# A change to a kernel

A Trainium2 kernel in raw Bass. Each change is traced through the code before it is run; then its result is given, and at the end why.

## The inputs

From the reference program:

~~~python
kernel_name = 'mk_gnn_ffn_d4_gnn_r8_32a928'
~~~

The reference program's inputs, by name, type and shape:

~~~text
x: float32 [256, 768]
src: int32 [4096]
dst: int32 [4096]
edge_type_3: int32 [4096]
L0_gnn_query_embs: float32 [8, 64, 768]
L0_gnn_W_rel1: float32 [3, 768, 768]
L0_gnn_W_root1: float32 [768, 768]
L0_gnn_b1: float32 [768]
L0_gnn_W_rel2: float32 [3, 768, 768]
L0_gnn_W_root2: float32 [768, 768]
L0_gnn_b2: float32 [768]
L0_gnn_Wg: float32 [768, 1536]
L0_gnn_bg: float32 [768]
L0_gnn_Wq: float32 [768, 1536]
L0_gnn_bq: float32 [768]
L0_ffn_g1: float32 [768]
L0_ffn_b1: float32 [768]
L0_ffn_g2: float32 [768]
L0_ffn_b2: float32 [768]
L0_ffn_Wr: float32 [768]
L0_ffn_br: float32 []
L0_ffn_Wq: float32 [768, 768]
L0_ffn_bq: float32 [768]
L0_ffn_Wk: float32 [768, 768]
L0_ffn_bk: float32 [768]
L0_ffn_Wv: float32 [768, 768]
L0_ffn_bv: float32 [768]
L0_ffn_Wo: float32 [768, 768]
L0_ffn_bo: float32 [768]
L0_ffn_Wm: float32 [768, 768]
L0_ffn_bm: float32 [768]
L0_ffn_W1: float32 [768, 384]
L0_ffn_bf1: float32 [384]
L0_ffn_W2: float32 [384, 768]
L0_ffn_bf2: float32 [768]
L1_gnn_W1: float32 [768, 1024]
L1_gnn_a_src1: float32 [4, 256]
L1_gnn_a_dst1: float32 [4, 256]
L1_gnn_b1: float32 [1024]
L1_gnn_g1: float32 [1024]
L1_gnn_be1: float32 [1024]
L1_gnn_Wr1: float32 [768, 1024]
L1_gnn_br1: float32 [1024]
L1_gnn_W2: float32 [1024, 768]
L1_gnn_a_src2: float32 [1, 768]
L1_gnn_a_dst2: float32 [1, 768]
L1_gnn_b2: float32 [768]
L1_gnn_g2: float32 [768]
L1_gnn_be2: float32 [768]
L1_gnn_Wr2: float32 [1024, 768]
L1_gnn_br2: float32 [768]
L1_ffn_Wr: float32 [8, 768]
L1_ffn_Wi: float32 [8, 384, 768]
L1_ffn_bi: float32 [8, 384]
L1_ffn_Wo: float32 [8, 768, 384]
L1_ffn_bo: float32 [8, 768]
L2_gnn_W1: float32 [1024, 768]
L2_gnn_att_src1: float32 [8, 128]
L2_gnn_att_dst1: float32 [8, 128]
L2_gnn_b1: float32 [1024]
L2_gnn_W2: float32 [768, 1024]
L2_gnn_att_src2: float32 [1, 768]
L2_gnn_att_dst2: float32 [1, 768]
L2_gnn_b2: float32 [768]
L2_ffn_gate_w: float32 [8, 768]
L2_ffn_gate_b: float32 [8]
L2_ffn_W1: float32 [8, 768, 768]
L2_ffn_B1: float32 [8, 768]
L2_ffn_W3: float32 [8, 768, 768]
L2_ffn_B3: float32 [8, 768]
L2_ffn_W2: float32 [8, 384, 768]
L2_ffn_B2: float32 [8, 768]
L2_ffn_Ws1: float32 [768, 768]
L2_ffn_Bs1: float32 [768]
L2_ffn_Ws3: float32 [768, 768]
L2_ffn_Bs3: float32 [768]
L2_ffn_Ws2: float32 [384, 768]
L2_ffn_Bs2: float32 [768]
L3_gnn_W: float32 [64, 64]
L3_gnn_attn_l: float32 [1, 12, 64]
L3_gnn_attn_r: float32 [1, 12, 64]
L3_gnn_W_res: float32 [64, 64]
L3_ffn_W_qkv: float32 [2304, 768]
L3_ffn_b_qkv: float32 [2304]
L3_ffn_W_gate: float32 [8, 768]
L3_ffn_b_gate: float32 [8]
L3_ffn_A: float32 [8, 16, 768]
L3_ffn_B_lora: float32 [8, 2304, 16]
L3_ffn_W_proj: float32 [768, 768]
L3_ffn_b_proj: float32 [768]
~~~

## The kernel

This version passes the check below. Parts that the changes do not touch are left out, as marked.

~~~python
from contextlib import ExitStack
import concourse.bass as bass
from concourse import mybir
P = 128
F32 = mybir.dt.float32
BF16 = mybir.dt.bfloat16
FR = mybir.dt.float32r
I32 = mybir.dt.int32
I16 = mybir.dt.int16
ALU = mybir.AluOpType
ACT = mybir.ActivationFunctionType
AX = mybir.AxisListType
N = 256
D = 768
KT = 6
NRAW = 6
TILE = 768
UNIT = 3 * TILE
NPAIR = 4
NROW = 3
BIG = -1.0e30
# ... lines 22 to 42 left out
class Queue:
    def __init__(self, sem):
        self.sem, self.count, self.items = sem, 0, []
    def do(self, fn, *after):
        self.count += 1
        self.items.append((after, fn, self.sem, 1))
        return (self.sem, self.count)
    def quiet(self, fn, *after):
        self.items.append((after, fn, None, 0))
    def dma(self, fn, sem, *after):
        self.items.append((after, fn, sem, 16))
    def emit(self, eng):
        seen = {}
        for after, fn, sem, inc in self.items:
# ... lines 57 to 61 left out
            if sem is not None:
                ins.then_inc(sem, inc)
class Bank:
    def __init__(self, t):
        self.t, self.free = t, ()
class Slot:
    def __init__(self, ap, sem):
        self.ap, self.sem, self.loads, self.free = ap, sem, 0, ()
def build(nc, dr, out, dbg=None):
    ctx = ExitStack()
    with ctx:
        def sb(name, n, dt=F32):
            return ctx.enter_context(nc.sbuf_tensor(name, [P, n], dt))
# ... lines 75 to 78 left out
        ring = [Slot(sb(f"w{i}", UNIT), newsem(f"s_w{i}")) for i in range(NRAW)]
        WH, WL = sb("WH", NPAIR * TILE, FR), sb("WL", NPAIR * TILE, FR)
        rows = [Slot(sb(f"r{i}", 1024), newsem(f"s_r{i}")) for i in range(NROW)]
        X = sb("X", 1536)
        XN = sb("XN", 1536)
        XTt = sb("XT", 1536)
        cp = sb("cp", NCOL)
        Cn = sb("Cn", 512)
        NM = sb("NM", 512)
        C1 = sb("C1", 512)
        NM1 = sb("NM1", 512)
        AhTt = sb("AhT", 1536)
# ... lines 91 to 96 stand in the diff
        s_x, s_c, s_e, s_q, s_f, s_out, s_dbg = (newsem(n) for n in (
            "s_x", "s_c", "s_e", "s_q", "s_f", "s_out", "s_dbg"))
        V, S, G, T, L = Queue(s_v), Queue(s_s), Queue(s_g), Queue(s_t), Queue(None)
        L2 = S
        x3 = X[:, :].rearrange("p (m f) -> p m f", m=2)
        xn3 = XN[:, :].rearrange("p (m f) -> p m f", m=2)
        XT = XTt[:, :].rearrange("p (k n) -> p k n", k=KT)
        AhT = AhTt[:, :].rearrange("p (r k n) -> p r k n", r=3, k=2)
        Cn3, NM3, C13, NM13 = (t[:, :].rearrange("p (m s) -> p m s", m=2) for t in (Cn, NM, C1, NM1))
        def col(name, i=0, n=None):
            a, w = COLS[name]
            return cp[:, a + i:a + i + (w - i if n is None else n)]
        ident = col("ident")
        sm_at = [0]
        def small(n):
            a = sm_at[0]
            sm_at[0] += n
            assert sm_at[0] <= 2560, sm_at[0]
            return SM[:, a:a + n]
        def wk(_at, **kw):
            n = 1
            for v in kw.values():
                n *= v
            names = list(kw)
            v = WK[:, _at:_at + n]
            if len(names) == 1:
                return v
            return v.rearrange("p (%s) -> p %s" % (" ".join(names), " ".join(names)),
                               **{k: kw[k] for k in names[:-1]})
        turn = [0, 0]
        def load(name, index, unit):
            s = ring[turn[0] % NRAW]
            turn[0] += 1
            src = dr[name] if index is None else dr[name][index]
            w = min(UNIT, src.shape[1] - unit * UNIT)
            src = src[:, unit * UNIT:unit * UNIT + w]
            L.dma(lambda e, s=s, src=src, w=w: e.dma_start(s.ap[:, 0:w], src), s.sem, *s.free)
            s.loads += 1
            s.tok = (s.sem, 16 * s.loads)
# ... lines 136 to 140 left out
        class Stream:
            def __init__(self, names, split=True, after=(), low=None):
                self.todo, self.tiles, self.at, self.split, self.after = [], [], 0, split, tuple(after)
                self.unit, self.low = None, low or V
                npair[0] += npair[0] % 2
                for name, index in names:
                    n = dr[name].shape[-1] // TILE
                    self.todo += [(name, index, j, n) for j in range(n)]
            def make(self):
                name, index, j, n = self.todo[len(self.tiles)]
                if j % 3 == 0:
                    self.unit = load(name, index, j // 3)
                u, o = self.unit, (j % 3) * TILE
                t = Tile()
                t.unit, t.last, t.raw, t.tok = u, j % 3 == 2 or j == n - 1, u.ap[:, o:o + TILE], u.tok
                if self.split:
                    i = npair[0] % NPAIR
                    npair[0] += 1
                    t.pair = i
                    h, l = WH[:, i * TILE:(i + 1) * TILE], WL[:, i * TILE:(i + 1) * TILE]
                    a = S.do(lambda e: e.activation(h, t.raw, ACT.Copy), u.tok, *pairs_free[i], *self.after)
                    a = self.low.do(lambda e: e.tensor_tensor(l, t.raw, h, ALU.subtract), a)
                    t.h, t.l, t.tok = h, l, a
                    if t.last:
                        u.free = (a,)
                self.tiles.append(t)
            def get(self, n=1):
                if self.split:
                    while len(self.tiles) < min(len(self.todo), self.at + NPAIR):
                        self.make()
                else:
                    while len(self.tiles) < self.at + n:
                        self.make()
                r = self.tiles[self.at:self.at + n]
                self.at += n
                return r
            def prime(self):
                if self.split:
                    while len(self.tiles) < min(len(self.todo), NPAIR - 1):
                        self.make()
            def done(self, tiles, tok):
                for t in tiles:
                    if self.split:
                        pairs_free[t.pair] = (tok,)
                    elif t.last:
                        t.unit.free = (tok,)
        def parts(w_is_left, wh, wl, x):
            if wl is None:
                return [(wh, x)] if w_is_left else [(x, wh)]
            xh, xl = x
            if w_is_left:
                return [(wh, xh), (wh, xl), (wl, xh)]
            return [(xh, wh), (xh, wl), (xl, wh)]
        def gemm_T(st, nf, kt, xs, after, evac):
            toks = []
            for f in range(nf):
                (t,) = st.get()
                b = bank()
                n = 256
                pr_ = []
                for k in range(kt):
                    if st.split:
                        pr_ += parts(True, t.h[:, k * P:(k + 1) * P], t.l[:, k * P:(k + 1) * P], xs(k))
                        n = xs(k)[0].shape[-1]
                    else:
                        pr_ += parts(True, t.raw[:, k * P:(k + 1) * P], None, xs(k))
                        n = xs(k).shape[-1]
                tk = mm(b, b.t[:, 0:n], pr_, [t.tok, *after])
                st.done([t], tk)
                r = evac(f, b.t[:, 0:n], tk)
                b.free = (r,)
                toks.append(r)
            return toks, tk
        def gemm_N(st, kt, xs, after, evac, nn=768, extra=None, more=None):
# ... lines 215 to 217 left out
            for c in range(0, nn, step):
# ... lines 219 to 221 left out
                for m in range(2):
# ... lines 223 to 226 left out
                    pr_ = []
                    for k in range(kt):
# ... lines 229 to 232 left out
                        ms = slice(m * P, (m + 1) * P)
                        i = tl[0].pair
                        wh = view(WH[:, i * TILE:(i + len(tl)) * TILE])
                        wl = view(WL[:, i * TILE:(i + len(tl)) * TILE])
# ... lines 237 to 241 left out
                    if h + w == 512 or last:
                        c0 = c - h
# ... lines 244 to 248 left out
        def load_row(name, width, parts=None):
            s = rows[turn[1] % NROW]
            turn[1] += 1
            if parts is None:
                L.dma(lambda e, s=s: e.dma_start(s.ap[:, 0:width], dr[name].partition_broadcast(P)), s.sem, *s.free)
            else:
                L.dma(lambda e, s=s: e.dma_start(s.ap[0:parts, 0:width], dr[name]), s.sem, *s.free)
            s.loads += 1
            s.tok = (s.sem, 16 * s.loads)
            return s
        bt = [0]
        def bank():
            b = banks[bt[0] % 8]
            bt[0] += 1
            return b
        def mm(b, o, pairs, after, first=True, last=True):
            n = len(pairs)
            tok = None
            for i, pr_ in enumerate(pairs):
                l, r = pr_[0], pr_[1]
                a = tuple(after) + tuple(b.free) if i == 0 else ()
                a += tuple(pr_[2:])
                fn = lambda e, l=l, r=r, st=(i == 0 and first), sp=(i == n - 1 and last): e.matmul(
                    o, l, r, start=st, stop=sp, skip_group_check=not (first and last))
                if i == n - 1:
                    tok = T.do(fn, *a)
                else:
                    T.quiet(fn, *a)
            return tok
# ... lines 278 to 281 left out
        def copy(o, i, *after):
            ev[0] += 1
            if ev[0] % 2:
                return S.do(lambda e: e.activation(o, i, ACT.Copy), *after)
            return V.do(lambda e: e.tensor_copy(o, i), *after)
        def act(o, i, f, *after, bias=0.0, scale=1.0, accum=None):
            kw = dict(bias=bias, scale=scale)
            if accum is not None:
                kw["accum_out"] = accum
            return S.do(lambda e: e.activation(o, i, f, **kw), *after)
        def tt(o, a, b, op, *after, q=None):
            return (q or V).do(lambda e: e.tensor_tensor(o, a, b, op), *after)
        def ts(o, a, s1, s2, op0, op1, *after, q=None):
            if op1 is None:
                return (q or V).do(lambda e: e.tensor_scalar(o, a, s1, None, op0), *after)
            return (q or V).do(lambda e: e.tensor_scalar(o, a, s1, s2, op0, op1), *after)
        def stt(o, a, s, b, op0, op1, *after):
            return V.do(lambda e: e.scalar_tensor_tensor(out=o, in0=a, scalar=s, in1=b, op0=op0, op1=op1), *after)
        def red(o, a, op, *after, negate=None):
# ... lines 301 to 307 stand in the diff
            sts = [small(12), small(12)]
            for m in range(2):
                for c in range(2):
                    t = V.do(lambda e, m=m, c=c: e.bn_stats(
                        sts[m][:, 6 * c:6 * c + 6], src[:, m, c * half:(c + 1) * half]), *per_tile(after, m))
# ... lines 313 to 321 stand in the diff
            bs = [bank() for _ in range(kt // 2)]
            for m in range(2):
                for k in range(kt):
                    b, h = bs[k // 2], (k % 2) * 256
                    t = tr(b, b.t[:, h + m * P:h + (m + 1) * P], src[:, m, k * P:(k + 1) * P], per_tile(after, m))
                    if m and k % 2:
                        b.tok = t
            toks = []
            for k in range(0, kt, 2):
                b = bs[k // 2]
                if evac2 is not None:
                    r = evac2(k, b.t[:, :].rearrange("p (k n) -> p k n", k=2), b.tok)
                    b.free = (r,)
                    toks.append(r)
                elif evac is not None:
                    r = [evac(k + h, b.t[:, h * 256:h * 256 + 256], b.tok) for h in range(2)]
                    b.free = tuple(r)
                    toks += r
                else:
                    t = copy(dst[:, k:k + 2, :], b.t[:, :].rearrange("p (k n) -> p k n", k=2), b.tok, *dst_free)
                    b.free = (t,)
                    toks += [t, t]
            return toks
        def lin_node(lhs, after, w, wtok, n, evac, extra=None):
            toks, t = [], None
            for m in range(2):
                for c0 in range(0, n, 512):
                    c1 = min(n, c0 + 512)
                    b = bank()
                    o = b.t[:, 0:c1 - c0]
                    pairs = [(l[:, m * P:(m + 1) * P], r[:, c0:c1]) for l, r in zip(lhs, w)]
                    if extra is not None:
                        pairs.append(extra(m, c0, c1))
                    t = mm(b, o, pairs, tuple(after) + tuple(wtok))
                    r = evac(m, c0, c1, o, t)
                    b.free = (r,)
                    toks.append(r)
            return toks, t
        def lin_T(w, f, rhs, after, n=256):
            b = bank()
            o = b.t[:, 0:n]
# ... lines 363 to 368 stand in the diff
        def to_split(k, p, t, *after):
            return split(XSv[:, 0, k, :], XSv[:, 1, k, :], p, t, *after)
        def xs_split(k):
            return XSv[:, 0, k, :], XSv[:, 1, k, :]
        def pair(lt, *more):
            return ([lt[0], *more], [lt[1], *more])
        def tiles(v, k):
            return [v[:, i, :] for i in range(k)]
        MARKS.append(("adj", len(T.items)))
        ei = wk(16640, a=96).bitcast(I32)
        L.dma(lambda e: e.dma_start(ei, dr["edges"]), s_e)
        L.dma(lambda e: e.dma_start(x3, dr["x"].rearrange("(m p) f -> p m f", p=P)), s_x)
        L.dma(lambda e: e.dma_start(cp[:, :], dr["cols"]), s_c)
        ctok = (s_c, 16)
        qT = wk(0, k=6, n=512)
        L.dma(lambda e: e.dma_start(wk(0, n=3072), dr["queries"]), s_q)
        lt = ln(x3, xn3, D, [(s_x, 16), ctok])
        xtt = to_T(xn3, KT, XT, pair(lt, ctok))
        qh, ql = (v[:, :].rearrange("p (k n) -> p k n", k=6) for v in (AS, XS))
        sq = Stream([("Wgq", None)], after=[(s_q, 16)], low=G)
# ... lines 389 to 401 left out
        for c in range(NEDGE_T):
# ... lines 403 to 405 left out
            for j in range(6):
                fn = lambda e, j=j, u=u, c=c: e.matmul(
# ... lines 408 to 442 left out
        nmt = ts(NM[:, :], Cn[:, :], 0.0, BIG, ALU.is_equal, ALU.mult, ctot)
# ... lines 444 to 446 left out
        c1t = ts(NM1[:, :], C1[:, :], 0.0, BIG, ALU.is_equal, ALU.mult, t)
# ... lines 448 to 651 left out
        xt = to_nodes(r, lambda c, p, t: tt(x3[:, :, c], x3[:, :, c], p, ALU.add, t))
        ndbg = [0]
        dbg_after = []
        def snapshot(toks):
            if dbg is None:
                return []
            i = ndbg[0]
            ndbg[0] += 1
            L.dma(lambda e: e.dma_start(dbg[i].rearrange("(m p) f -> p m f", p=P), x3), s_dbg, *toks)
            return [(s_dbg, 16 * ndbg[0])]
        xt = list(xt) + snapshot(xt)
# ... lines 663 to 720 left out
        st = Stream([("f0Wq", None), ("f0Wk", None), ("f0Wv", None)], after=xt)
        st.prime()
        lt = ln(x3, xn3, D, xt)
# ... lines 724 to 727 left out
            def f(k, p, t):
                t = act(nT[:, k, :], p, ACT.Identity, t, bias=col(be, k, 1), scale=col(g, k, 1))
                nt.append(t)
                split(XSv[:, 0, k, :], XSv[:, 1, k, :], nT[:, k, :], t)
                return t
            return f
        nt = []
        to_T(HN, KT, nT, pair(lt2), evac=affine_split("f0g1", "f0b1"))
        ns = (V.sem, V.count)
# ... lines 737 to 740 left out
        zb.free = (srt,)
        qA, kA = wk(3072, k=6, n=256), wk(4608, k=6, n=256)
        vA = wk(6144, m=2, f=768)
        qk, _ = gemm_T(st, 6, 6, xs_split, [ns], lambda f, p, t: act(
            qA[:, f, :], p, ACT.Identity, t, bias=col("f0bq", f, 1)))
# ... lines 746 to 750 left out
        b.free = (t,)
# ... lines 752 to 765 left out
        a, _ = gemm_T(st, 6, 6, xs_split, [ns], lambda f, p, t: act(
            kA[:, f, :], p, ACT.Identity, t, bias=col("f0bk", f, 1)))
# ... lines 768 to 775 left out
        b.free = (mrt,)
# ... lines 777 to 781 left out
        b.free = (mtt,)
        rb = load_row("f0bv", 768)
        vt, vlast = gemm_N(st, 6, xs_split, [ns],
                           lambda m, c0, c1, p, t: tt(vA[:, m, c0:c1], p, rb.ap[:, c0:c1], ALU.add, t, rb.tok))
        rb.free = tuple(vt)
# ... lines 787 to 811 left out
        st = Stream([("f0Wom", None), ("f0W12", None)])
        rb = load_row("f0bom", 768, parts=2)
        hx = wk(0, m=2, f=768)
        toks = []
        ob = {}
        for c in range(0, 768, 256):
# ... lines 818 to 821 left out
            for part in range(2):
                if part:
                    to = st.get(2)
                src = (lambda k: xs_split(k)) if part == 0 else (lambda k: (GSv[:, 0, k, :], GSv[:, 1, k, :]))
                i = to[0].pair
                wh = WH[:, i * TILE:(i + 2) * TILE].rearrange("p (t k c) -> p t k c", t=2, k=6)
                wl = WL[:, i * TILE:(i + 2) * TILE].rearrange("p (t k c) -> p t k c", t=2, k=6)
                for m in range(2):
                    b = ob[m]
                    pr_ = []
                    for k in range(6):
                        x = src(k)
                        ms = slice(m * P, (m + 1) * P)
# ... lines 835 to 839 left out
                    for q, pp in enumerate(pr_):
                        fn = lambda e, pp=pp, o=o, a=(part == 0 and q == 0), z=(part == 1 and q == n - 1): e.matmul(
                            o, pp[0], pp[1], start=a, stop=z, skip_group_check=True)
                        aft = [*pp[2:]]
# ... lines 844 to 849 left out
                    if part and (h + 256 == 512 or c == 512):
                        c0 = c - h
# ... lines 852 to 855 left out
        rb.free = (t,)
        ot = toks
        lt = ln(hx, xn3, D, ot)
        nt = []
        to_T(xn3, KT, nT, pair(lt, t), evac=affine_split("f0g2", "f0b2"))
        ns = (V.sem, V.count)
        gtmp = wk(3072, k=3, n=256)
        GH = [GS[:, 1536 * i:1536 * (i + 1)].rearrange("p (a k n) -> p a k n", a=2, k=3) for i in range(2)]
        def gelu_split(i, bias, *free):
            def f(k, p, t):
                t = act(gtmp[:, k, :], p, ACT.Gelu, t, bias=bias(k))
                return split(GH[i][:, 0, k, :], GH[i][:, 1, k, :], gtmp[:, k, :], t, *free)
            return f
        gt, _ = gemm_T(st, 3, 6, xs_split, [ns], gelu_split(0, lambda k: col("f0bf1", k, 1)))
        rb = load_row("f0bf2", 768)
        t = tt(x3, x3, hx, ALU.add, *ot)
        t = tt(x3, x3, rb.ap[:, 0:768].unsqueeze(1).broadcast_to((P, 2, 768)), ALU.add, t, rb.tok)
        rb.free = (t,)
        xt, t = gemm_N(st, 3, lambda k: (GH[0][:, 0, k, :], GH[0][:, 1, k, :]), gt, lambda m, c0, c1, p, tk, t=t: tt(
            x3[:, m, c0:c1], x3[:, m, c0:c1], p, ALU.add, tk, t))
# ... lines 876 to 893 stand in the diff
                    t = tt(t4, x4, r4, ALU.mult, *after, row.tok, *([t] if t else []))
                    t = red(a[:, m, :], t4, ALU.add, t)
# ... lines 896 to 904 stand in the diff
            mx = small(2 * H).rearrange("p (m h) -> p m h", m=2)
            for h0 in range(0, H, 2):
                h1 = min(H, h0 + 2)
                b = bank()
                for h in range(h0, h1):
                    for k in range(2):
                        t = tr(b, b.t[:, (h - h0) * 256 + k * P:(h - h0) * 256 + (k + 1) * P],
                               asr[:, k, h:h + 1].broadcast_to((P, P)), (ast, adt))
                for h in range(h0, h1):
                    for m in range(2):
                        r = ttr(E[:, m, h, :], b.t[:, (h - h0) * 256:(h - h0 + 1) * 256], NMm[:, m, :], ALU.add,
                                ALU.max, 3.0 * BIG, mx[:, m, h:h + 1], t, *cmt)
                b.free = (r,)
            if during is not None:
                during()
            b1, b2, den = (small(2 * H).rearrange("p (m h) -> p m h", m=2) for _ in range(3))
            t = tt(mx, mx, ads, ALU.add, r)
            t = stt(mx, mx, 0.2, mx, ALU.mult, ALU.max, t)
            t2 = stt(b2, ads, 0.2, mx, ALU.mult, ALU.subtract, t)
# ... lines 924 to 927 left out
            toks = []
# ... lines 929 to 948 left out
            def agg(h):
# ... lines 950 to 955 left out
                for m in range(2):
                    for c0 in range(0, C, 512):
                        c1 = min(C, c0 + 512)
# ... lines 959 to 964 left out
                        if j == per - 1 or h == H - 1:
                            q = o_evac(m, h - j, h + 1, c0, c1, b.t[:, 0:j * C + c1 - c0], den[:, m, :], (t, dt))
                            b.free = (q,)
                            toks.append(q)
                pfree[h % 3] = (t,)
            for h in range(H + 2):
                if h < H:
                    soft(h)
                if 1 <= h < H + 1:
                    turn_p(h - 1)
                if h >= 2:
                    agg(h - 2)
            return toks, t
        def scale_evac(dst, C):
            def f(m, h0, h1, c0, c1, p, den, toks):
                if c1 - c0 < C:
                    return V.do(lambda e: e.tensor_scalar(dst[:, m, c0:c1], p, den[:, h0:h0 + 1], None, ALU.mult),
                                *toks)
                n = h1 - h0
                return tt(dst[:, m, h0 * C:h1 * C].rearrange("p (h c) -> p h c", h=n),
# ... lines 985 to 1013 stand in the diff
                o += [ups[i], downs[i - 1]]
            return o + [downs[n - 1]]
        def to_XS(lt, keep=False):
            def evac2(k, p, t):
                if keep:
                    r = copy(XT[:, k:k + 2, :], p, t)
                    split(XSv[:, 0, k:k + 2, :], XSv[:, 1, k:k + 2, :], XT[:, k:k + 2, :], r)
                    return r
                return split(XSv[:, 0, k:k + 2, :], XSv[:, 1, k:k + 2, :], p, t)
            r = to_T(xn3, KT, XT, pair(lt), evac2=evac2)
            return [*r, (V.sem, V.count)]
        MARKS.append(("L1gnn", len(T.items)))
# ... lines 1026 to 1078 stand in the diff
            q = small(2 * n * n).rearrange("p (m e j) -> p m e j", m=2, e=n)
            sel = small(2 * n).rearrange("p (m e) -> p m e", m=2)
            for m in range(2):
                vj = val[:, m, :].unsqueeze(1).broadcast_to((P, n, n))
                ve = val[:, m, :].unsqueeze(2).broadcast_to((P, n, n))
                a = tt(q[:, m, :, :], vj, ve, ALU.is_equal, t)
                a = tt(q[:, m, :, :], q[:, m, :, :], lt8[:, 0:n, 0:n], ALU.mult, a)
                b = tt(g[:, m, :, :], vj, ve, ALU.is_gt, t)
                b = tt(g[:, m, :, :], g[:, m, :, :], q[:, m, :, :], ALU.add, a, b)
                b = red(sel[:, m, :], g[:, m, :, :], ALU.add, b)
            return sel, ts(sel, sel, 2.0, None, ALU.is_lt, None, b)
        def gate_logits(wname, xT, xtt):
            b = bank()
            wvw = col(wname).rearrange("p (k e) -> p k e", k=6)
            for m in range(2):
                t = mm(b, b.t[:, 8 * m:8 * m + 8],
                       [(xT[:, k, m * P:(m + 1) * P], wvw[:, k, :]) for k in range(6)], xtt)
# ... lines 1096 to 1115 left out
        st = Stream(ups_downs(8, [("f1Wi", e) for e in range(8)], [("f1Wo", e) for e in range(8)]), after=xt)
        st.prime()
        lt = ln(x3, xn3, D, xt)
        xtt = to_XS(lt, keep=True)
# ... lines 1120 to 1122 left out
        b.free = (t,)
# ... lines 1124 to 1128 left out
        xt = [None] * 4
        def biases(comb, n, row):
            cT, cTt = comb_T(comb, n, cbt, 0)
            rb = load_row(row, 768, parts=n)
# ... lines 1133 to 1141 left out
        def down(gt, comb, e, gi):
            idx = [0]
            def evac(m, c0, c1, p, t):
                i = 2 * m + (1 if c0 else 0)
                xv = x3[:, m, c0:c1]
                xt[i] = stt(xv, p, comb[:, m, e:e + 1], xv, ALU.mult, ALU.add, t, xt[i], cbt) if comb is not None \
                    else tt(xv, xv, p, ALU.add, t, xt[i])
                return xt[i]
            G_ = GH[gi]
            _, t = gemm_N(st, 3, lambda k: (G_[:, 0, k, :], G_[:, 1, k, :]), gt, evac)
            gfree[gi] = (t,)
        for e in range(8):
            gt, _ = gemm_T(st, 3, 6, xs_split, xtt, gelu_split(e % 2, lambda k, e=e: col("f1bi", e * 3 + k, 1),
# ... lines 1155 to 1157 left out
            if pend:
                down(*pend.pop())
            pend.append((gt, comb, e, e % 2))
        down(*pend.pop())
        xt0 = list(xt) + snapshot(xt)
        MARKS.append(("L2gnn", len(T.items)))
        st = Stream([("g2W1", None)], after=xt0)
        st.prime()
        lt = ln(x3, xn3, D, xt0)
# ... lines 1167 to 1190 stand in the diff
            tl += [("f2Ws1", None), ("f2Ws3", None)] if e == 8 else [("f2W1", e)]
            if e:
                tl.append(("f2W2", e - 1))
            if e < 8:
                tl.append(("f2W3", e))
            else:
                tl[-3:] = [("f2Ws1", None), ("f2W2", 7), ("f2Ws3", None)]
        st = Stream(tl + [("f2Ws2", None)], after=xt0)
        st.prime()
        lt = ln(x3, xn3, D, xt0)
        xtt = to_XS(lt, keep=True)
        b, z, t = gate_logits("f2gw", XT, xtt)
        sc = small(16).rearrange("p (m e) -> p m e", m=2)
        t = V.do(lambda e, z=z: e.tensor_copy(sc, z), t)
        b.free = (t,)
        sm, t = softmax8(sc, t)
        t = norm8(sc, sc, sm, t)
        sg = small(16).rearrange("p (m e) -> p m e", m=2)
        t = tt(sg, sc, col("f2gb").unsqueeze(1).broadcast_to((P, 2, 8)), ALU.add, t)
        gs = small(8).rearrange("p (m g) -> p m g", m=2)
        t = red(gs, sg.rearrange("p m (g a) -> p m g a", a=2), ALU.add, t)
        keep, t = top2(gs, 4, t)
# ... lines 1213 to 1226 left out
        for e in range(9):
# ... lines 1228 to 1230 left out
            H = hb[i]
            r1, _ = gemm_T(st, 6, 6, xs_split, xtt, lambda f, p, t: act(
# ... lines 1233 to 1235 left out
            r3, _ = gemm_T(st, 6, 6, xs_split, [], lambda f, p, t: stt(
# ... lines 1237 to 1250 left out
        xt = list(xt) + snapshot(xt)
# ... lines 1252 to 1256 left out
        lt = ln(x3, xn3, D, xt)
        xtt = to_T(xn3, KT, XT, pair(lt))
# ... lines 1259 to 1263 left out
        for m in range(2):
            for k in range(6):
                if k % 2 == 0:
                    b = bank()
                h = (k % 2) * 256
                t = mm(b, b.t[:, h:h + 256], [(XT[:, k, m * P:(m + 1) * P], BD)], [*xtt, ctok])
                if k % 2:
                    pv = b.t[:, :].rearrange("p (k a n) -> p k a n", k=2, a=2)
                    c0 = (k - 1) * P
                    fo = ft[:, m, c0:c0 + 256].rearrange("p (k n) -> p k n", k=2)
                    ro = res[:, m, c0:c0 + 256].rearrange("p (k n) -> p k n", k=2)
                    t1 = act(fo, pv[:, :, 0, :], ACT.Copy, t, *xt[:4])
                    t2 = V.do(lambda e, ro=ro, pv=pv: e.tensor_copy(ro, pv[:, :, 1, :]), t, t1, *xt[:4])
                    b.free = (t1, t2)
                    ftt.append(t1)
                    rtt.append(t2)
        rs, rd = load_row("g3al", 768), load_row("g3ar", 768)
# ... lines 1281 to 1288 stand in the diff
        st.prime()
        lt = ln(x3, xn3, D, xt)
        xtt = to_XS(lt, keep=True)
        b, z, t = gate_logits("f3gw", XT, xtt)
        pr = small(16).rearrange("p (m e) -> p m e", m=2)
        t = tt(pr, z, col("f3gb").unsqueeze(1).broadcast_to((P, 2, 8)), ALU.add, t)
        b.free = (t,)
        sm, t = softmax8(pr, t)
        t = norm8(pr, pr, sm, t)
        sel, t = top2(pr, 8, t)
        t = tt(pr, pr, sel, ALU.mult, t)
        t = ts(pr, pr, 2.0, None, ALU.mult, None, t)
        A6 = [LA[:, k * P:(k + 1) * P] for k in range(6)]
        ad = wk(0, m=2, f=128)
        adt = []
        for m in range(2):
            b = bank()
            t2 = mm(b, b.t[:, 0:P], [(XT[:, k, m * P:(m + 1) * P], A6[k]) for k in range(6)], [*xtt, ltok])
# ... lines 1307 to 1314 left out
        bs = [bank() for _ in range(3)]
        for f in range(6):
            (w,) = st.get()
            b, h = bs[f // 2], (f % 2) * 256
            pr_ = [x for k in range(6) for x in parts(True, w.h[:, k * P:(k + 1) * P], w.l[:, k * P:(k + 1) * P],
                                                      xs_split(k))]
            for q, pp in enumerate(pr_):
                fn = lambda e, pp=pp, b=b, h=h, a=(q == 0 and f % 2 == 0): e.matmul(
# ... lines 1323 to 1334 left out
        b.free = (adTt,)
# ... lines 1336 to 1346 left out
        for f in range(6):
            (w,) = st.get()
            b = bank()
            pr_ = [x for k in range(6) for x in parts(True, w.h[:, k * P:(k + 1) * P], w.l[:, k * P:(k + 1) * P],
# ... lines 1351 to 1356 left out
        rb = load_row("f3bv", 768)
# ... lines 1358 to 1360 left out
        rb.free = tuple(vt)
        ctt = attention(qA, kA, vA, [*qk, *vt], 5120, lambda k, p, t: to_split(k, p, t, vlast))
        rb = load_row("f3bp", 768)
        t = tt(x3, x3, bcast2(rb, 768), ALU.add, rb.tok, *lt)
        xt, t = gemm_N(st, 6, xs_split, ctt, lambda m, c0, c1, p, tk, t=t: tt(
# ... lines 1366 to 1368 left out
        L.quiet(lambda e: e.wait_ge(s_out, 16))
        if dbg is not None:
            L.quiet(lambda e: e.wait_ge(s_dbg, 16 * ndbg[0]))
# ... lines 1372 to 1374 left out
        def _(e):
            L.emit(e)
        @block.scalar
        def _(e):
            S.emit(e)
        @block.vector
        def _(e):
            V.emit(e)
        @block.gpsimd
        def _(e):
            G.emit(e)
        @block.tensor
        def _(e):
            T.emit(e)
def _lay(i):
    import numpy as np
    def W(w):
        k, n = w.shape
        return w.reshape(k // P, P, n).transpose(1, 0, 2).reshape(P, -1)
    def T6(w):
        k, n = w.shape
        return w.reshape(k // P, P, n // P, P).transpose(1, 2, 0, 3).reshape(P, -1)
    def T3(w):
# ... lines 1398 to 1404 stand in the diff
    def C(v):
        return np.asarray(v).reshape(-1, P).T
    def wide(v):
        v = np.asarray(v).reshape(-1)
        return np.broadcast_to(v, (P, v.size))
    a = {}
    i = {k: np.asarray(v) for k, v in i.items()}
    a["x"] = i["x"]
    a["edges"] = np.concatenate([i[k].reshape(P, NEDGE_T) for k in ("src", "dst", "edge_type_3")], 1)
    a["queries"] = W(i["L0_gnn_query_embs"].reshape(512, D).T)
    for n in ("1", "2"):
        a["Wrel" + n] = np.stack([T6(w) for w in i["L0_gnn_W_rel" + n]])
# ... lines 1417 to 1422 left out
    a["f0W12"] = np.concatenate([T6(i["L0_ffn_W1"]), T3(i["L0_ffn_W2"])], 1)
# ... lines 1424 to 1479 left out
def kernel(**inputs):
# ... lines 1481 to 1484 left out
    dr = {k: nc.dram_tensor(k + "_in", v.shape, mybir.dt.from_np(v.dtype), kind="ExternalInput").ap()
# ... lines 1486 to 1491 left out
~~~

## The check

Each version is built for the chip and then run in the instruction-level simulator with its race detector on. The run must end, and the outputs must be finite and agree with the reference within bounds. A version can fail by a data race, a semaphore race, a deadlock, NaN or inf, wrong values, a read of memory that it has not written, or a refusal by the build. The simulator fills memory that was never written with NaN and refuses most reads of bytes that still belong to an earlier tile.

## Change 1, to the kernel above

~~~diff
--- before.py
+++ after.py
@@ -91,6 +91,8 @@
         SM = sb("SM", 2560)
         with nc.sbuf_tensor("pad", [P, 8192], F32), nc.sbuf_tensor("AS", [P, 3072], FR) as AS, \
                 nc.sbuf_tensor("XS", [P, 3072], FR) as XS, nc.sbuf_tensor("GS", [P, 3072], FR) as GS:
+            pass
+        with nc.sbuf_tensor("pad8", [P, 13312], F32), nc.sbuf_tensor("HS", [P, 4096], FR) as HS:
             pass
         WK = sb("WK", 17408)
         s_v, s_s, s_g, s_t = newsem("s_v"), newsem("s_s"), newsem("s_g"), newsem("s_t")
@@ -301,7 +303,15 @@
             if negate:
                 return V.do(lambda e: e.tensor_reduce(o, a, AX.X, op, negate=True), *after)
             return V.do(lambda e: e.tensor_reduce(o, a, AX.X, op), *after)
+        tiny = small(1)
+        tinyt = (V.do(lambda e: e.memset(tiny, 1.0)),)
         def ln(src, dst, F, after, dst_free=()):
+            ag, rs, t = ln_stats(src, F, after)
+            return [V.do(lambda e, m=m: e.tensor_scalar(
+                dst[:, m, 0:F], src[:, m, 0:F], ag[:, m, 0:1], rs[:, m:m + 1], ALU.subtract, ALU.mult), t, *dst_free)
+                for m in range(2)]
+        def ln_stats(src, F, after):
+            act(tiny, tiny, ACT.Sqrt, *tinyt)
             half = F // 2
             ag = small(4).rearrange("p (m a) -> p m a", m=2)
             rs = small(2)
@@ -313,9 +323,7 @@
                 t = V.do(lambda e, m=m: e.bn_aggr(ag[:, m, :], sts[m]), t)
             t = act(rs, ag[:, :, 1], ACT.Sqrt, t, bias=col("eps"))
             t = V.do(lambda e: e.reciprocal(rs, rs), t)
-            return [V.do(lambda e, m=m: e.tensor_scalar(
-                dst[:, m, 0:F], src[:, m, 0:F], ag[:, m, 0:1], rs[:, m:m + 1], ALU.subtract, ALU.mult), t, *dst_free)
-                for m in range(2)]
+            return ag, rs, t
         def per_tile(after, m):
             return after[m] if isinstance(after, tuple) else after
         def to_T(src, kt, dst, after, evac=None, dst_free=(), evac2=None):
@@ -363,6 +371,7 @@
             t = mm(b, o, [(l[:, f * P:(f + 1) * P], r) for l, r in zip(w, rhs)], after)
             return b, o, t
         ASv, XSv, GSv = (v[:, :].rearrange("p (a k n) -> p a k n", a=2, k=6) for v in (AS, XS, GS))
+        HSv = HS[:, :].rearrange("p (a k n) -> p a k n", a=2, k=8)
         def split(h, l, src, *after, low=None):
             a = S.do(lambda e: e.activation(h, src, ACT.Copy), *after)
             return (low or V).do(lambda e: e.tensor_tensor(l, src, h, ALU.subtract), a)
@@ -876,18 +885,22 @@
         xt = list(xt) + snapshot(xt)
         def ttr(o, a, b, op0, op1, init, acc, *after):
             return V.do(lambda e: e.tensor_tensor_reduce(o, a, b, 1.0, init, op0, op1, acc), *after)
-        def head_dots(xl, H, C, row_s, row_d, after, tmp):
+        def head_dots(xl, H, C, row_s, row_d, after, tmp, ready):
             res = []
             t = None
+            if ready is not None:
+                ab = [small(2 * H).rearrange("p (m h) -> p m h", m=2) for _ in range(2)]
+                for h in range(H):
+                    for m in range(2):
+                        for a, row in zip(ab, (row_s, row_d)):
+                            i, n = (2 * h + m) * C % 3072, h * C
+                            t = ttr(tmp[:, i:i + C], xl[:, m, n:n + C], row.ap[:, n:n + C], ALU.mult, ALU.add, 0.0,
+                                    a[:, m, h:h + 1], *ready(m, h), row.tok, *after, *([t] if t else []))
+                row_s.free = row_d.free = (t,)
+                return [(a, t) for a in ab]
             for row in (row_s, row_d):
                 a = small(2 * H).rearrange("p (m h) -> p m h", m=2)
                 for m in range(2):
-                    if H <= 8:
-                        for h in range(H):
-                            t = ttr(tmp[:, h * C:(h + 1) * C], xl[:, m, h * C:(h + 1) * C],
-                                    row.ap[:, h * C:(h + 1) * C], ALU.mult, ALU.add, 0.0, a[:, m, h:h + 1],
-                                    *after, row.tok, *([t] if t else []))
-                        continue
                     x4 = xl[:, m, :].rearrange("p (h c) -> p h c", h=H)
                     r4 = row.ap[:, 0:H * C].rearrange("p (h c) -> p h c", h=H)
                     t4 = tmp[:, 0:H * C].rearrange("p (h c) -> p h c", h=H)
@@ -896,9 +909,10 @@
                 row.free = (t,)
                 res.append((a, t))
             return res
-        def gat(H, C, xl, xlt, row_s, row_d, Cm, NMm, cmt, E0, o_evac, free=(), during=None):
+        def gat(H, C, xl, xlt, row_s, row_d, Cm, NMm, cmt, E0, o_evac, free=(), during=None, ready=None):
             tmp = WK[:, E0:E0 + 3072]
-            (asr, ast), (ads, adt) = head_dots(xl, H, C, row_s, row_d, [*xlt, *free], tmp)
+            (asr, ast), (ads, adt) = head_dots(
+                xl, H, C, row_s, row_d, [*(() if ready else xlt), *free], tmp, ready)
             E = wk(E0, m=2, h=H, n=256)
             PT = [wk(E0 + 2 * H * 256 + 512 * i, k=2, n=256) for i in range(3)]
             F = [wk(E0 + 2 * H * 256 + 1536 + 512 * i, m=2, n=256) for i in range(3)]
@@ -985,29 +999,49 @@
                           p.rearrange("p (h c) -> p h c", h=n),
                           den[:, h0:h1].unsqueeze(2).broadcast_to((P, n, C)), ALU.mult, *toks)
             return f
+        def scale_add(dst, src, C, *after):
+            def f(m, h0, h1, c0, c1, p, den, toks):
+                for h in range(h0, h1):
+                    a = h * C + c0
+                    o = (h - h0) * C
+                    t = stt(dst[:, m, a:a + c1 - c0], p[:, o:o + c1 - c0], den[:, h:h + 1], src(m, slice(a, a + c1 - c0)),
+                            ALU.mult, ALU.add, *toks, *after)
+                return t
+            return f
         def bcast2(row, n):
             return row.ap[:, 0:n].unsqueeze(1).broadcast_to((P, 2, n))
-        def lin8(name, src, after, evac):
+        def lin8(name, after, evac):
+            st = Stream([(name, None)])
             toks = []
             for u in range(3):
-                w = load8(name, u)
-                W = w.ap[:, 0:2048].rearrange("p (k c) -> p k c", k=8)
-                for m in range(2):
-                    b = bank()
-                    t = mm(b, b.t[:, 0:256], [(src[:, k, m * P:(m + 1) * P], W[:, k, :]) for k in range(8)],
-                           [*after, w.tok])
-                    r = evac(m, u * 256, (u + 1) * 256, b.t[:, 0:256], t)
-                    b.free = (r,)
-                    toks.append(r)
-                w.free = (t,)
+                bs = [bank(), bank()]
+                for k in range(8):
+                    j = (8 * u + k) % 3
+                    if j == 0:
+                        (w,) = st.get()
+                    aft = [w.tok] if j == 0 else []
+                    wh, wl = w.h[:, j * 256:(j + 1) * 256], w.l[:, j * 256:(j + 1) * 256]
+                    for m in range(2):
+                        ms = slice(m * P, (m + 1) * P)
+                        pr_ = parts(False, wh, wl, (HSv[:, 0, k, ms], HSv[:, 1, k, ms]))
+                        b = bs[m]
+                        for q, pp in enumerate(pr_):
+                            fn = lambda e, pp=pp, b=b, a=(k == 0 and q == 0), z=(k == 7 and q == 2): e.matmul(
+                                b.t[:, 0:256], pp[0], pp[1], start=a, stop=z)
+                            x = []
+                            if q == 0:
+                                x = aft + (list(b.free) if k == 0 else []) + (list(after[k]) if u == 0 else [])
+                            if q == 2 and (k == 7 or (m == 1 and j == 2)):
+                                t = T.do(fn, *x)
+                            else:
+                                T.quiet(fn, *x)
+                        if k == 7:
+                            r = evac(m, u * 256, (u + 1) * 256, b.t[:, 0:256], t)
+                            b.free = (r,)
+                            toks.append(r)
+                    if j == 2:
+                        st.done([w], t)
             return toks
-        def load8(name, u):
-            s = ring[turn[0] % NRAW]
-            turn[0] += 1
-            L.dma(lambda e: e.dma_start(s.ap[:, 0:2048], dr[name][u]), s.sem, *s.free)
-            s.loads += 1
-            s.tok = (s.sem, 16 * s.loads)
-            return s
         def ups_downs(n, ups, downs):
             o = [ups[0]]
             for i in range(1, n):
@@ -1026,53 +1060,63 @@
         st = Stream([("g1W1", None)], after=xt)
         st.prime()
         lt = ln(x3, xn3, D, xt)
-        xtt = to_XS(lt, keep=True)
+        xtt = to_XS(lt)
         xl = wk(0, m=2, f=1024)
         xlt, _ = gemm_N(st, 6, xs_split, xtt, lambda m, c0, c1, p, t: copy(xl[:, m, c0:c1], p, t), nn=1024)
         rT = wk(2048, k=8, n=256)
         rt = []
         def skip1():
-            a, _ = gemm_T(Stream([("g1Wr1", None)], split=False), 8, 6, lambda k: XT[:, k, :], xtt,
+            a, _ = gemm_T(Stream([("g1Wr1", None)]), 8, 6, xs_split, xtt,
                           lambda f, p, t: act(rT[:, f, :], p, ACT.Identity, t, bias=col("g1br1", f, 1)))
             rt.extend(a)
-        rs, rd = load_row("g1as1", 1024), load_row("g1ad1", 1024)
+        rs, rd, rb = load_row("g1as1", 1024), load_row("g1ad1", 1024), load_row("g1b1", 1024)
         o1 = wk(4096, m=2, f=1024)
-        ot, t = gat(4, 256, xl, xlt, rs, rd, C13, NM13, [c1t], 6144, scale_evac(o1, 256),
-                    during=skip1)
-        rb = load_row("g1b1", 1024)
-        t = tt(o1, o1, bcast2(rb, 1024), ALU.add, *ot, rb.tok)
-        rb.free = (t,)
-        lt = ln(o1, o1, 1024, [t])
+        ot, t = gat(4, 256, xl, xlt, rs, rd, C13, NM13, [c1t], 6144,
+                    scale_add(o1, lambda m, c: rb.ap[:, c], 256, rb.tok), during=skip1,
+                    ready=lambda m, h: [xlt[2 * (h // 2) + m]])
+        rb.free = tuple(ot)
+        lt = ln(o1, o1, 1024, ot)
         h1T = wk(0, k=8, n=256)
-        nt = to_T(o1, 8, h1T, lt, evac=lambda k, p, t: act(
-            h1T[:, k, :], p, ACT.Relu, t, *ot, bias=col("g1be1", k, 1), scale=col("g1g1", k, 1)))
-        h1t = tt(h1T, h1T, rT, ALU.add, *nt, *rt)
+        h1t = []
+        def hidden1(k, p, t):
+            for i in range(2):
+                t = act(h1T[:, k + i, :], p[:, i, :], ACT.Relu, t, *ot, bias=col("g1be1", k + i, 1),
+                        scale=col("g1g1", k + i, 1))
+            a = tt(h1T[:, k:k + 2, :], h1T[:, k:k + 2, :], rT[:, k:k + 2, :], ALU.add, t, *rt)
+            a = split(HSv[:, 0, k:k + 2, :], HSv[:, 1, k:k + 2, :], h1T[:, k:k + 2, :], a, *rt)
+            h1t.extend([[a], [a]])
+            return t
+        to_T(o1, 8, None, lt, evac2=hidden1)
         xl = wk(2048, m=2, f=768)
-        xlt = lin8("g1W2", h1T, [h1t], lambda m, c0, c1, p, t: copy(xl[:, m, c0:c1], p, t))
+        xlt = lin8("g1W2", h1t, lambda m, c0, c1, p, t: copy(xl[:, m, c0:c1], p, t))
         r2 = []
         def skip2():
-            rb = load_row("g1br2", 768)
-            r2t = lin8("g1Wr2", h1T, [h1t], lambda m, c0, c1, p, t: tt(
-                x3[:, m, c0:c1], x3[:, m, c0:c1], p, ALU.add, t, *lt))
-            r2t = tt(x3, x3, bcast2(rb, 768), ALU.add, *r2t, rb.tok)
-            rb.free = (r2t,)
-            r2.append(r2t)
+            rb, rc = load_row("g1br2", 768), load_row("g1be2", 768)
+            t = tt(x3, x3, bcast2(rb, 768), ALU.add, rb.tok, *lt)
+            t = tt(x3, x3, bcast2(rc, 768), ALU.add, rc.tok, t)
+            rb.free = rc.free = (t,)
+            r2.extend(lin8("g1Wr2", h1t, lambda m, c0, c1, p, a: tt(
+                x3[:, m, c0:c1], x3[:, m, c0:c1], p, ALU.add, t, a)))
         rs, rd = load_row("g1as2", 768), load_row("g1ad2", 768)
         o1 = wk(3584, m=2, f=768)
-        ot, t = gat(1, 768, xl, xlt, rs, rd, C13, NM13, [c1t], 6144, scale_evac(o1, 768),
-                    during=skip2)
-        rb = load_row("g1b2", 768)
-        t = tt(o1, o1, bcast2(rb, 768), ALU.add, *ot, rb.tok)
-        rb.free = (t,)
-        lt = ln(o1, o1, 768, [t])
-        rb = load_row("g1g2", 768)
-        t = tt(o1, o1, bcast2(rb, 768), ALU.mult, *lt, rb.tok)
-        rb.free = (t,)
-        rb = load_row("g1be2", 768)
-        t = tt(o1, o1, bcast2(rb, 768), ALU.add, t, rb.tok)
-        rb.free = (t,)
-        t = tt(x3, x3, o1, ALU.add, t, *r2)
-        xt = [t] + snapshot([t])
+        held = {}
+        def late(m, c):
+            return held["b"].ap[:, c]
+        def skip2_and_rows():
+            skip2()
+            held["b"], held["g"] = load_row("g1b2", 768), load_row("g1g2", 768)
+        def last_evac(m, h0, h1, c0, c1, p, den, toks):
+            return scale_add(o1, late, 768, held["b"].tok)(m, h0, h1, c0, c1, p, den, toks)
+        ot, t = gat(1, 768, xl, xlt, rs, rd, C13, NM13, [c1t], 6144, last_evac, during=skip2_and_rows)
+        held["b"].free = tuple(ot)
+        rg = held["g"]
+        ag, rr, t = ln_stats(o1, 768, ot)
+        xt = []
+        for m in range(2):
+            a = stt(o1[:, m, :], o1[:, m, :], ag[:, m, 0:1], rg.ap[:, 0:768], ALU.subtract, ALU.mult, t, rg.tok)
+            xt.append(stt(x3[:, m, :], o1[:, m, :], rr[:, m:m + 1], x3[:, m, :], ALU.mult, ALU.add, a, *r2))
+        rg.free = tuple(xt)
+        xt = xt + snapshot(xt)
         lt8 = col("lt8").rearrange("p (e j) -> p e j", e=8)
         def top2(val, n, t):
             g = small(2 * n * n).rearrange("p (m e j) -> p m e j", m=2, e=n)
@@ -1167,24 +1211,27 @@
         xtt = to_XS(lt)
         xl = wk(0, m=2, f=1024)
         xlt, _ = gemm_N(st, 6, xs_split, xtt, lambda m, c0, c1, p, t: copy(xl[:, m, c0:c1], p, t, *xt0[:4]), nn=1024)
-        rs, rd = load_row("g2as1", 1024), load_row("g2ad1", 1024)
+        rs, rd, rb = load_row("g2as1", 1024), load_row("g2ad1", 1024), load_row("g2b1", 1024)
         o1 = wk(2048, m=2, f=1024)
-        ot, t = gat(8, 128, xl, xlt, rs, rd, Cn3, NM3, [nmt], 6144, scale_evac(o1, 128))
-        rb = load_row("g2b1", 1024)
-        t = tt(o1, o1, bcast2(rb, 1024), ALU.add, *ot, rb.tok)
-        rb.free = (t,)
-        h1T = wk(4096, k=8, n=256)
-        nt = to_T(o1, 8, h1T, [t], evac=lambda k, p, t: act(h1T[:, k, :], p, ACT.Relu, t))
+        ot, t = gat(8, 128, xl, xlt, rs, rd, Cn3, NM3, [nmt], 6144,
+                    scale_add(o1, lambda m, c: rb.ap[:, c], 128, rb.tok),
+                    ready=lambda m, h: [xlt[2 * (h // 4) + m]])
+        rb.free = tuple(ot)
+        h1t = []
+        def hidden2(k, p, t):
+            a = act(HSv[:, 0, k:k + 2, :], p, ACT.Relu, t)
+            a = stt(HSv[:, 1, k:k + 2, :], p, 0.0, HSv[:, 0, k:k + 2, :], ALU.max, ALU.subtract, a)
+            h1t.extend([[a], [a]])
+            return a
+        to_T(o1, 8, None, ot, evac2=hidden2)
         xl = wk(0, m=2, f=768)
-        xlt = lin8("g2W2", h1T, nt, lambda m, c0, c1, p, t: copy(xl[:, m, c0:c1], p, t, *ot))
-        rs, rd = load_row("g2as2", 768), load_row("g2ad2", 768)
-        o1 = wk(2048, m=2, f=768)
-        ot, t = gat(1, 768, xl, xlt, rs, rd, Cn3, NM3, [nmt], 6144, scale_evac(o1, 768))
-        rb = load_row("g2b2", 768)
-        t = tt(o1, o1, bcast2(rb, 768), ALU.add, *ot, rb.tok)
-        rb.free = (t,)
-        t = tt(x3, x3, o1, ALU.add, t)
-        xt0 = [t] + snapshot([t])
+        xlt = lin8("g2W2", h1t, lambda m, c0, c1, p, t: copy(xl[:, m, c0:c1], p, t, *ot))
+        rs, rd, rb = load_row("g2as2", 768), load_row("g2ad2", 768), load_row("g2b2", 768)
+        tx = tt(x3, x3, bcast2(rb, 768), ALU.add, rb.tok, *lt)
+        rb.free = (tx,)
+        xt0, t = gat(1, 768, xl, xlt, rs, rd, Cn3, NM3, [nmt], 6144,
+                     scale_add(x3, lambda m, c: x3[:, m, c], 768, tx))
+        xt0 = list(xt0) + snapshot(xt0)
         MARKS.append(("L2ffn", len(T.items)))
         tl = []
         for e in range(9):
@@ -1281,8 +1328,7 @@
         o1 = wk(3072, m=2, f=768)
         ot, t = gat(12, 64, ft, ftt, rs, rd, Cn3, NM3, [nmt], 4608, scale_evac(o1, 64))
         t = tt(o1, o1, res, ALU.add, *ot, *rtt)
-        t = ts(o1, o1, 0.0, None, ALU.max, None, t)
-        t = tt(x3, x3, o1, ALU.add, t)
+        t = stt(x3, o1, 0.0, x3, ALU.max, ALU.add, t)
         xt = [t] + snapshot([t])
         MARKS.append(("L3ffn", len(T.items)))
         st = Stream([("f3Wqkv", 0), ("f3Wqkv", 1), ("f3Wqkv", 2), ("f3Wp", None)], after=xt)
@@ -1398,7 +1444,7 @@
         k, n = w.shape
         return w.reshape(k // P, P, n // 256, 256).transpose(1, 2, 0, 3).reshape(P, -1)
     def T8(w):
-        return np.stack([W(w[:, c * 256:(c + 1) * 256]) for c in range(3)])
+        return w.reshape(8, P, 3, 256).transpose(1, 2, 0, 3).reshape(P, -1)
     def two(a, b, n):
         a, b = (v.reshape(P, -1, n * TILE) for v in (a, b))
         return np.stack([a, b], 2).reshape(P, -1)
~~~

### Trace

**Step 1. The hunks, in order.**
1. `pad8` and `HS` (4096 float32r words) are placed and closed before `WK`.
2. `tiny`, one word of `SM`; `ln` is split into `ln_stats` plus the normalise, with an extra Sqrt on `tiny`.
3. `HSv`, shape [P, 2, 8, 256].
4. `head_dots` gains `ready`; its `H <= 8` branch goes. `gat` passes `ready`.
5. `scale_add`; `lin8` becomes a split Stream over two banks per `u`; `load8` goes.
6. First GNN: `XT` copy dropped, split `g1Wr1`, bias folded into evacuation, new row order, `hidden1`, fused tail.
7. Second GNN: `hidden2`, aggregation straight into `x3`.
8. Third GNN: one `stt` replaces `ts` and `tt`.
9. `T8` yields a 2-D array.

**Step 2. Where HS lies.** 13312 + 4096 = 17408, exactly the length of `WK`, so HS is WK words 13312 to 17408. By the first block, AS is 8192–11264, XS 11264–14336, GS 14336–17408. HS therefore shares 1024 words with XS and covers GS. No SBUF is added.

Can HS be written while XS is still read? In the first GNN, XS is last read by `skip1`. `split(HSv..., a, *rt)` waits for `rt`, the evacuations of those matmuls. In the second GNN, XS is read only by `gemm_N`; `hidden2` waits for later transposes on the same TensorE queue, and the Trainium skill states for TensorE that matmuls start and complete in program order. Later writers of XS and GH (`to_XS`, `gelu_split`) also wait for TensorE tokens issued after the last HS matmul. Closed.

**Step 3. Does attention scratch reach XS or HS?** First gat, H=4, E0=6144: E to 8192, PT to 9728, F to 11264, where XS begins. This matters because `skip1` now reads XS during that gat. H=8: E to 10240, PT to 11776, F to 13312, where HS begins; XS is dead there. H=1: F ends at 9728, so HS survives for `g1Wr2`. Both boundaries meet exactly without overlap. Lines 929 to 948 are unseen; the printed regions are disjoint.

**Step 4. `tiny`.** `V.do(lambda e: e.memset(tiny, 1.0))` writes it and every Sqrt waits on `tinyt`; sqrt(1) stays 1. Do successive in-place Sqrts race on ScalarE? Each is followed in its `ln_stats` by `act(rs, ...)`, whose higher s_s count `reciprocal` waits for. The normalised output leads through TensorE to later ScalarE evacuations that wait, before the next `ln_stats`. The chain orders them. `SM` grows by one word; its total against 2560 cannot be formed.

**Step 5. `head_dots` with `ready`.** `gemm_N` evacuates when `h + w == 512 or last`, c outer and m inner, so `xlt` is (c0=0,m0), (0,m1), (512,m0), (512,m1). For C=256, h=0 gives index m and h=3 gives 2+m: columns 768–1024 lie in the second half. For C=128, h=4 gives 2+m, column 512. Correct.

`tmp` ends at 2048 words of its 3072. Each `ttr` waits the preceding `t`. Dropping full `xlt` from `after` leaves E protected: transposes wait `ast`, the final dot, which has met all four evacuations. The first `tmp` write waits `xlt[0]`, behind all earlier TensorE work. H=1 takes the multiply-and-reduce branch, with [P,1,768] reduced to [P,1]; its free lists are still set.

**Step 6. `scale_add`.** For C=256 a bank holds two heads: p offsets 0 and 256, destinations h·256. For C=768, chunks 0–512 and 512–768 use o=0. PSUM enters only as `in0`; the scalar and `in1` are SBUF, so the one-PSUM-input rule holds. Is returning only the last token enough for `b.free`? Every VectorE `do` increments s_v, and the Trainium skill gives VectorE a strict FIFO, so the last count covers earlier ones.

**Step 7. `lin8` by hand.** 6144 words give 8 tiles of three 256-word chunks, 24 = 3×8. `T8` puts chunk (u,k) at (8u+k)·256, matching `j`. u=0,k=0: j=0, get tile 0 (tiles 0–3 made). k=2: j=2, the m=1 last product is a `T.do`, then `done`. k=3: get makes tile 4 in tile 0's pair, whose free token exists. u=1,k=7: index 15, j=0; the tile carries into u=2. u=2,k=7: index 23, j=2; both m products carry tokens, the last goes to `done`.

Each accumulation has its own bank: start at k=0,q=0, stop at k=7,q=2. Two groups interleave, but the clear is per bank, so neither disturbs the other. `b.free` is waited at k=0. HS waits appear at u=0 for every k and both m; later u follow on the same queue. The load widths are 2304, 2304, 1536. Whether left-out code still names `load8` is not shown.

**Step 8. `hidden1`.** The Relu waits `*ot` before overwriting xl at 0–2048. The add waits the second Relu and `rt`; the first is earlier on s_s. Returning the Relu token frees the bank correctly, since later work reads only SBUF. HS high precedes low, and `h1t` holds the low token. `xl` at 2048–3584 overwrites rT, but its evacuation at k=7 needs all eight `h1t` entries, after rT was read.

**Step 9. Rows and deadlock.** Three slots a, a+1, a+2. g1: as1=a, ad1=a+1, b1=a+2, freed by dots and `ot`. as2=a, ad2=a+1. `skip2`: br2=a+2, be2=a, both after frees were set. Then b2=a+1, g2=a+2, freed by the bias adds. Every awaited token precedes the load and depends only on earlier loads: be2 waits for dots, which need `g1W2`, already queued. `held` is filled by `during` before any `agg`. Second GNN repeats three slots with frees assigned. No cycle.

**Step 10. Arithmetic of the tails.** First: (o1−mean)·g2, times rstd, plus x3, which already holds br2, be2 and Wr2; b2 is in o1. All additions are waited through `r2`. The `lt` seen by `skip2` is the later ln, whose s_v count covers the earlier x3 reads. Second: `tx` waits `lt`, and evacuation waits `tx`. `hidden2` gives max(p,0) minus the rounded Relu and returns the VectorE token, after both PSUM readers. Third: max(o1,0)+x3 equals the old pair. `g1Wr1` with three split products stays close to float32.

**Step 11. Weighing.** No printed line yields a fault. The riskiest access is HS over the tail of XS while `skip1` reads XS; `split(HSv..., a, *rt)` closes it. Residual doubt rests on left-out lines and the `SM` total. The forecast is that the version will pass.

Verdict before the run: it passes the check (chance of passing: 83 in 100).

### Result

The version failed with a data race.

~~~text
RaceCondition: Single-core race (core 0)
READ(SM) without proper synchronization with prior op WRITE(SM) which is Activation instruction #404, but this READ is only synchronized with Activation instructions through #403.
Prior Instruction I-1185 : ACT Activation out=[dt.float32@SM_set:[[2560, 128], [1, 1]]] in=[dt.float32@SM_set:[[2560, 128], [1, 1]], 0, 1, 0] func=ActivationFunctionType.Sqrt  update:S[s_s]++1
Current Instruction I-1188 : ACT Activation out=[dt.float32@SM_set:[[2560, 128], [1, 1]]] in=[dt.float32@SM_set:[[2560, 128], [1, 1]], 0, 1, 0] func=ActivationFunctionType.Sqrt  update:S[s_s]++1
~~~

## Trying a fix

Both I-1185 (ACT #404, the prior write) and I-1188 (the current read) are Sqrt over one SM word with bias 0: the new `act(tiny, tiny, ACT.Sqrt, *tinyt)`. Each waits only for the memset, so nothing directly orders one call after another; I-1188 is synchronized through #403 only. Step 4 relied on ScalarE evacuations between two `ln_stats`. That chain is absent where one normalisation follows another with only VectorE work between: `act(rs, ...)` waits for statistics, and its result reaches VectorE alone. Likely the pair is `lt` and `lt2` before `to_T(HN, ...)`, whose second call is in left-out lines. A repair must make each Sqrt wait for its predecessor. Holding the latest token inside `ln_stats` covers every caller, without more SM words.

~~~diff
--- before.py
+++ after.py
@@ -305,5 +305,5 @@
             return V.do(lambda e: e.tensor_reduce(o, a, AX.X, op), *after)
         tiny = small(1)
-        tinyt = (V.do(lambda e: e.memset(tiny, 1.0)),)
+        tinyt = [V.do(lambda e: e.memset(tiny, 1.0))]
         def ln(src, dst, F, after, dst_free=()):
             ag, rs, t = ln_stats(src, F, after)
@@ -312,5 +312,5 @@
                 for m in range(2)]
         def ln_stats(src, F, after):
-            act(tiny, tiny, ACT.Sqrt, *tinyt)
+            tinyt[0] = act(tiny, tiny, ACT.Sqrt, tinyt[0])
             half = F // 2
             ag = small(4).rearrange("p (m a) -> p m a", m=2)
~~~

The first Sqrt waits for the memset and each later one for the s_s count of the previous Sqrt, which orders both its read and its write. That count belongs to an earlier instruction of the same queue, so no cycle arises, and no SM word is added. The run may have stopped before the changed GNN lines, so a second fault could still show there; the traced waits and regions make that less likely than a pass. Chance of passing: 85 in 100.

The patched version passed the check.

The pass confirms that waiting on the latest Sqrt's token closes the race; the patched version was not run on a chip. It cures the fault, since `tinyt[0]` orders the read and the write of `tiny` after the previous call. It gives up only the freedom to start that Sqrt before the previous one is complete. That `lt` and `lt2` are the pair remains a guess at left-out lines. The try's "must" is too strict: a fresh output word for each Sqrt, with the input word left as the memset wrote it, would remove this race as well.

## Why change 1 failed

The message shows the rule for this pair: on ScalarE a read needs a wait or an explicit drain after the earlier write, even on one engine. Before the change, ScalarE wrote only `rs` in `ln`, and each call took a new `small(2)` for it.

On a chip the code shows no harm: `tiny` feeds only itself, starts at 1.0, and a stale read changes no result. Not run on a chip.

The trace in hindsight. Step 4 went wrong at "The chain orders them." That chain orders VectorE behind the Sqrt. It reaches ScalarE again only when a later ScalarE instruction waits on that work, such as an evacuation behind TensorE, and the step assumed one between every two `ln_stats`.

The printed code gave no such guarantee: `ln` returns VectorE tokens, the next `act(tiny, ...)` waits only on `tinyt`, and the name `lt2`, apart from `lt`, pointed to a likely second normalisation in the f0 layer before `to_T(HN, ...)`.

Step 11's "No printed line yields a fault" falls with step 4. Step 9 misnames one release: slot a+1 was freed by the dots over `g1ad2`, and only a+2 by the bias adds; its conclusion stands.

To carry over. When a helper called many times updates a shared word in place, check that each call is ordered after the previous call's write, by its own wait, by an explicit drain or by a chain of waits that holds for every pair of calls, and test two calls back to back; a wait on the first memset does not order the later calls among themselves.
